# A change to a kernel

A Trainium2 kernel in raw Bass. Each change is traced through the code before it is run; then its result is given, and at the end why.

## The inputs

From the reference program:

~~~python
kernel_name = 'mk_seq_preln_d2_jaxref_r8_1499e8'
~~~

The reference program's inputs, by name, type and shape:

~~~text
L0_attn_hidden_states: float32 [4, 1024, 128]
L0_attn_wq: float32 [128, 128]
L0_attn_bq: float32 [128]
L0_attn_wk: float32 [128, 128]
L0_attn_bk: float32 [128]
L0_attn_wv: float32 [128, 128]
L0_attn_bv: float32 [128]
L0_attn_wo: float32 [128, 128]
L0_attn_bo: float32 [128]
L0_attn_wfq: float32 [128, 128]
L0_attn_bfq: float32 [128]
L0_attn_wfg: float32 [128, 128]
L0_attn_bfg: float32 [128]
L0_attn_up: float32 [16, 1, 8]
L0_attn_uz: float32 [16, 1, 8]
L0_ffn_gate_w: float32 [64, 128]
L0_ffn_gate_b: float32 [64]
L0_ffn_w1: float32 [64, 88, 128]
L0_ffn_w2: float32 [64, 128, 88]
L0_ffn_w3: float32 [64, 88, 128]
L0_ffn_ws1: float32 [176, 128]
L0_ffn_ws2: float32 [128, 176]
L0_ffn_ws3: float32 [176, 128]
L1_attn_ln1_g: float32 [128]
L1_attn_ln1_b: float32 [128]
L1_attn_wq: float32 [128, 128]
L1_attn_wk: float32 [128, 128]
L1_attn_wv: float32 [128, 128]
L1_attn_wo: float32 [128, 128]
L1_attn_bo: float32 [128]
L1_attn_ln2_g: float32 [128]
L1_attn_ln2_b: float32 [128]
L1_attn_w_ff1: float32 [128, 512]
L1_attn_b_ff1: float32 [512]
L1_attn_w_ff2: float32 [512, 128]
L1_attn_b_ff2: float32 [128]
L1_attn_w_d: float32 [128, 128]
L1_attn_b_d: float32 [128]
L1_ffn_router_w: float32 [8, 128]
L1_ffn_gate_w: float32 [8, 128, 256]
L1_ffn_gate_b: float32 [8, 256]
L1_ffn_up_w: float32 [8, 128, 256]
L1_ffn_up_b: float32 [8, 256]
L1_ffn_down_w: float32 [8, 256, 128]
L1_ffn_down_b: float32 [8, 128]
~~~

## The kernel

This version passes the check below. Parts that the changes do not touch are left out, as marked.

~~~python
from contextlib import ExitStack
import concourse.bass as bass
from concourse import mybir
F32 = mybir.dt.float32
F32R = mybir.dt.float32r
BF16 = mybir.dt.bfloat16
I32 = mybir.dt.int32
U32 = mybir.dt.uint32
ALU = mybir.AluOpType
ACT = mybir.ActivationFunctionType
X_AXIS = mybir.AxisListType.X
P = 128
D = 128
B, S = 4, 1024
NT = B * S // P
TB = S // P
H0, DH0 = 16, 8
GH = 4
NG = H0 // GH
R = 32
EPS = 1e-5
START = 1
def stand_alone(eng):
    eng.nop(nofuse=True)
class Steps:
    def __init__(self, eng, sem, base=0, alone=False):
        self.eng, self.sem, self.base, self.alone, self.n = eng, sem, base, alone, 0
    def done(self, ins):
        ins.then_inc(self.sem, 1)
        self.n += 1
    def settle(self):
        self.eng.wait_ge(self.sem, self.base + self.n)
        if self.alone:
            stand_alone(self.eng)
    def do(self, ins):
        self.done(ins)
        self.settle()
def project_batches(nc, t, sem, ps):
    ctx = ExitStack()
    with ctx:
        def sb(name, shape, dt=F32):
            return ctx.enter_context(nc.sbuf_tensor(name, shape, dt))
# ... lines 43 to 51 left out
        half = sb("half", [P, TB])
# ... lines 53 to 58 left out
        ez = sb("ez", [P, TB, 2, H0])
        g1 = sb("g1", [P, TB, 2, H0])
        g2 = sb("g2", [P, TB, H0])
        g3 = sb("g3", [P, TB, H0])
        X, qkv, gco = t["X"], t["qkv"], t["gco"]
        loaded, st_own, own, rst, trd, turned, xts, act, pe = (sem("p1_" + n) for n in (
            "loaded", "stat_steps", "dve_steps", "rstd_ready", "xn_ready", "xn_turned", "xn_copied",
            "act_steps", "pe_steps"))
        tok, evac = sem("p1_qkv_ready"), sem("p1_qkv_taken")
        halfs = sem("p1_half_ready")
        block = ctx.enter_context(nc.Block())
        @block.sync
        def _(sp):
            for b in range(B):
                sp.dma_start(X[:, b * TB:(b + 1) * TB, :],
                             t["x"][b].rearrange("(t p) d -> p t d", p=P)).then_inc(loaded, 16)
            for i, n in enumerate(("wq", "wk", "wv")):
                sp.dma_start(wqkv[:, i * D:(i + 1) * D], t[n]).then_inc(loaded, 16)
# ... lines 77 to 89 stand in the diff
        def batches(eng, body):
            body(0, True, False)
            with eng.Fori(1, B - 1) as b:
                body(b, False, False)
# ... lines 94 to 106 stand in the diff
            s0 = Steps(dve, own)
            for i in range(2):
                s0.done(dve.tensor_scalar(upz[:, i, :], hmask[:], cols[:, 3 + i:4 + i], None, ALU.mult))
            s0.do(dve.tensor_tensor(cbias[:, 0:1], cols[:, 1:2], cols[:, 2:3], ALU.add))
            def statistics(b):
                s = Steps(dve, st_own, b * STAT_STEPS, alone=True)
                for i in range(TB):
                    s.done(dve.bn_stats(stats[:, i, :], X[:, b * TB + i, :]))
                s.settle()
                for i in range(TB):
# ... lines 117 to 119 left out
                assert s.n == STAT_STEPS
            def normalise(b):
                dve.wait_ge(rst, b + 1)
                for i in range(TB):
                    last = dve.tensor_scalar(xn[:, i, :], X[:, b * TB + i, :], mv[:, i, 0:1],
                                             rstd[:, i:i + 1], ALU.subtract, ALU.mult)
                last.then_inc(trd, 1)
            def body(b, first, last):
                s = Steps(dve, own, 3 + b * DVE_STEPS, alone=True)
                dve.wait_ge(act, b * ACT_STEPS + 2)
                s.do(dve.reduce_sum(glo[:, 0:1], qT[:], X_AXIS))
                s.do(dve.tensor_scalar(glo[:, 1:2], glo[:, 0:1], 1.0 / S, None, ALU.mult))
# ... lines 132 to 135 left out
                for i in range(TB):
                    dve.wait_ge(tok, b * TB + i + 1)
                    dve.tensor_tensor(qkv[:, b * TB + i, :], ps[4 + i % 2][:, 0:3 * D], biases[:],
                                      ALU.add).then_inc(evac, 1)
# ... lines 140 to 144 left out
                s.do(dve.tensor_scalar(g2[:], g2[:], float(S), -float(S // 2), ALU.mult, ALU.add))
                s.do(dve.tensor_tensor(g3[:], g1[:, :, 1, :], g1[:, :, 1, :], ALU.mult))
                s.done(dve.tensor_scalar(gco[:, bass.ds(b * TB, TB), 0, :], g3[:], -2.0 / S ** 2, None,
                                         ALU.mult))
                s.do(dve.scalar_tensor_tensor(out=gco[:, bass.ds(b * TB, TB), 1, :], in0=g3[:],
                                              scalar=4.0 / S ** 2, in1=g2[:], op0=ALU.mult, op1=ALU.mult))
                assert s.n == DVE_STEPS, s.n
# ... lines 152 to 155 left out
        def _(a):
            a.wait_ge(loaded, N_LOADED)
            def turned_rows(b):
                a.wait_ge(turned, b + 1)
                a.activation(xT[:], t["tp"][:], ACT.Copy).then_inc(xts, 1)
            def body(b, first, last):
                s = Steps(a, act, b * ACT_STEPS)
# ... lines 163 to 167 left out
                a.wait_ge(own, 3 + b * DVE_STEPS + 3)
# ... lines 169 to 171 left out
                a.wait_ge(own, 3 + b * DVE_STEPS)
# ... lines 173 to 175 left out
                assert s.n == ACT_STEPS
# ... lines 177 to 181 left out
        def _(e):
            e.wait_ge(loaded, N_LOADED)
# ... lines 184 to 188 left out
            def tokens(b, tiles, first):
                for i in tiles:
                    if i >= 2 or not first:
                        e.wait_ge(evac, b * TB + i - 1)
                    e.matmul(ps[4 + i % 2][:, 0:3 * D], xT[:, i * P:(i + 1) * P], wqkv[:],
                             start=True, stop=True).then_inc(tok, 1)
            def body(b, first, last_batch):
# ... lines 196 to 201 left out
                e.wait_ge(own, 3 + b * DVE_STEPS + 2)
# ... lines 203 to 205 left out
                                    start=True, stop=True)
                last.then_inc(pe, 1)
                tokens(b, range(2, 6), first)
                e.wait_ge(act, b * ACT_STEPS + 4)
                for i in range(TB):
                    last = e.matmul(ps[7][:, i * 2 * H0:(i + 1) * 2 * H0], cT[:, i * P:(i + 1) * P],
                                    upz[:].rearrange("p a h -> p (a h)"), start=True, stop=True)
                last.then_inc(pe, 1)
                tokens(b, range(6, TB), first)
                if not last_batch:
# ... lines 216 to 224 stand in the diff
    t["zeros"] = sb("zeros", [P, 512])
    t["qscale"] = sb("qscale", [P, TB])
    t["cleared"] = [(f32(t["qrow"][:]), 0.0), (t["qscale"][:], DH0 ** -0.5), (f32(t["mrow"][:]), 0.0),
                    (t["zeros"][:], 0.0), *((v[:], 0.0) for v in t["vaug"]),
                    *((f32(k[:]), 0.0) for k in t["kT"])]
def attend(nc, t, sem, ps):
    ctx = ExitStack()
    with ctx:
        def sb(name, shape, dt=F32):
            return ctx.enter_context(nc.sbuf_tensor(name, shape, dt))
        STEPS = 16
# ... lines 236 to 258 stand in the diff
            return [(at + c * apart, kind, u, c) for c in range(2)]
        def maxima(at, u):
            return [(at + (2 * j + c) * 0.225, "X", u, (j // TB, j % TB, c))
                    for j in range(GH * TB) for c in range(2)]\
                + halves(at + 14.8, "M", u)
        FIRST = sorted(halves(0, "Q", 0) + halves(0, "K", 0) + maxima(0.1, 0) + halves(8.2, "Q", 1, 1)
                       + halves(10.2, "K", 1, 1), key=lambda x: x[0])
        def batch_events(last):
            out = []
            for g in range(NG):
                k = g * STEPS
                if not (last and g + 1 == NG):
                    out += maxima(k + 0.1, g + 1)
                if not (last and g + 2 >= NG):
# ... lines 273 to 276 left out
            return sorted(out, key=lambda x: x[0]) + [(BS + 1, "C", 2 * NG - 1, None)]
# ... lines 278 to 280 left out
        assert NE % NB == 0
        class Events:
            def __init__(self, events, b=None):
                self.events, self.follows = events, b is not None
                self.base = 0 if b is None else NF + b * NE
                self.dve_base = 0 if b is None else NFD + b * NED
            def passed(self, n):
                return self.base + n
            def bank(self, n):
                return tp[(n + (NF if self.follows else 0)) % NB]
            def emptied(self, n):
                return START + self.dve_base + by_dve(self.events[:n])
        @block.sync
        def _(sp):
# ... lines 295 to 328 stand in the diff
                if u >= 2:
# ... lines 330 to 356 stand in the diff
                    stand_alone(pool)
                    for h in range(GH):
# ... lines 359 to 367 stand in the diff
                    spread(b, u)
            for u in range(2, NG):
                build(B - 1, u)
                spread(B - 1, u)
        @block.tensor
        def _(e):
            def turned(b, kind, u, c):
                return START + (b * NG + u) * 4 + (2 if kind == "K" else 0) + c + 1
            def event(b, ev, n):
                _, kind, u, at = ev.events[n]
                bank = ev.bank(n)
                if n < NB:
                    if ev.follows:
                        e.wait_ge(tp_free, ev.emptied(0))
                        e.wait_ge(qk_copied, START + (b * NG + 2) * 4)
                elif ev.events[n - NB][1] in "QK":
                    e.wait_ge(qk_copied, turned(b, *ev.events[n - NB][1:]))
                else:
                    e.wait_ge(tp_free, ev.emptied(n - NB + 1))
                if kind == "C":
                    e.wait_ge(half_copied, START + b * 2 * NG + u + 1)
                    for i in range(4):
                        last = e.transpose(bank[:, i * P:(i + 1) * P], ctxT[u % 2][:, i * P:(i + 1) * P],
                                           t["ident"][:])
                elif kind == "X":
                    h, i, c = at
                    if (h, i, c) == (0, 0, 0):
                        e.wait_ge(qk_copied, START + (b * NG + u) * 4 + 2)
                        e.wait_ge(k_spread, START + (b * NG + u + 1) * 2 * GH)
                    last = e.matmul(bank[:], qT[u % NG][:, i * P:(i + 1) * P],
                                    kT[u % NG][:, h, c * 512:(c + 1) * 512], start=True, stop=True)
                else:
# ... lines 400 to 406 stand in the diff
                                           f32(src[:, 4 * at + i, :, :]).rearrange("p h r -> p (h r)"),
                                           t["ident"][:])
                last.then_inc(tp_full, 1)
            def score_step(b, n):
                g, hf, kt, pair = n // 32, n // 16 % 2, n // 2 % 8, n % 2
                if n:
                    e.wait_ge(p_ready, START + b * 2 * BS + max(n - 1, 0))
                for j in range(2):
                    h = 2 * pair + j
                    last = e.matmul(scores[:, n % 2, j, :],
                                    kT[g][:, h, kt * P:(kt + 1) * P], qT[g][:, hf * QH:(hf + 1) * QH],
                                    start=True, stop=True)
                last.then_inc(s_ready, 1)
            def values_step(b, k):
                g, hf, kt = k // STEPS, k // 8 % 2, k % 8
                e.wait_ge(p_ready, START + b * 2 * BS + 2 * k + 2)
                if kt == 0:
                    e.wait_ge(half_copied, START + b * 2 * NG + 2 * g + hf)
                for h in range(GH):
                    last = e.matmul(ctxp[h * R:(h + 1) * R, :], vaug[g][:, kt, h, :],
                                    probs[:, (2 * k + h // 2) % 4, h % 2, :],
                                    start=(kt == 0), stop=(kt == 7))
                last.then_inc(pv_done, 1)
            def batch(b, last):
                ev = Events(batch_events(last), b)
                seen = [0]
                def events_to(place):
                    while seen[0] < len(ev.events) and ev.events[seen[0]][0] < place:
                        event(b, ev, seen[0])
                        seen[0] += 1
                for k in range(BS + 1):
                    if k < BS:
                        if k % STEPS == 0:
                            m = [x[1:3] for x in ev.events].index(("M", k // STEPS)) + 2 if k else 0
                            e.wait_ge(tp_free, ev.emptied(m))
# ... lines 442 to 451 left out
                event(0, first, n)
            with e.Fori(0, B - 1) as b:
                batch(b, False)
            batch(B - 1, True)
        @block.scalar
        def _(a):
            def operands(b, ev, n):
                _, kind, u, c = ev.events[n]
                bank, half = ev.bank(n), slice(c * 512, (c + 1) * 512)
                a.wait_ge(tp_full, START + ev.passed(n) + 1)
# ... lines 462 to 467 stand in the diff
            def context(b, u):
                a.wait_ge(pv_done, START + b * BS + 8 * (u + 1))
                a.activation(ctxT[u % 2][:], ctxp[:], ACT.Copy).then_inc(half_copied, 1)
            def batch(b, last):
                ev = Events(batch_events(last), b)
                turns = [n for n, x in enumerate(ev.events) if x[1] in "QK"]
                for n in range(2 * BS):
                    a.wait_ge(s_ready, b * 2 * BS + n + 1)
                    if n % 2 == 0:
                        a.wait_ge(pv_done, START + b * BS + max(n // 2 - 1, 0))
                    a.activation(probs[:, n % 4, :, :], scores[:, n % 2, :, :], ACT.Exp)\
                        .then_inc(p_ready, 1)
                    while turns and ev.events[turns[0]][0] < n // 2 + (1 if n % 2 else 0.3):
                        operands(b, ev, turns.pop(0))
                    if n % 2 and n // 2 % 8 == 0 and n > 1:
                        context(b, n // 16 - 1)
                context(b, 2 * NG - 1)
# ... lines 485 to 488 left out
            with a.Fori(0, B - 1) as b:
                batch(b, False)
            batch(B - 1, True)
        @block.vector
        def _(dve):
            def event(b, ev, n):
                _, kind, u, at = ev.events[n]
                bank = ev.bank(n)
                if kind in "QK":
                    return
                if kind == "M":
                    if at == 0:
                        dve.wait_ge(tp_free, ev.emptied(n))
                        s = Steps(dve, dve_own, (b * NG + u) * M_STEPS)
                        s.do(dve.tensor_tensor(rowmax[:], mx[:, :, :, 0], mx[:, :, :, 1], ALU.max))
                        s.do(dve.tensor_copy(mrow[:, :, :, 30], rowmax[:]))
                        s.do(dve.tensor_tensor(mrow[:, :, :, 31], rowmax[:], f32(mrow[:, :, :, 30]),
                                               ALU.subtract))
                        assert s.n == M_STEPS
                dve.wait_ge(tp_full, START + ev.passed(n) + 1)
                if kind == "C":
                    v = bank[:].rearrange("p (i h r) -> p i h r", i=4, h=GH)
                    dve.reciprocal(rden[:, u % 2], v[:, :, :, DH0]).then_inc(dve_c, 1)
                    dve.wait_ge(dve_c, b * 2 * NG + u + 1)
                    g, hf = u // 2, u % 2
                    o = att[:, bass.ds(b * TB + 4 * hf, 4), g * R:(g + 1) * R]\
                        .rearrange("p i (h d) -> p i h d", h=GH)
                    dve.tensor_tensor(o, v[:, :, :, 0:DH0],
                                      rden[:, u % 2].unsqueeze(3).broadcast_to([P, 4, GH, DH0]),
                                      ALU.mult).then_inc(tp_free, 1)
                elif kind == "X":
                    h, i, c = at
                    dve.reduce_max(mx[:, i, h, c:c + 1], bank[:], X_AXIS).then_inc(tp_free, 1)
                else:
                    q = qT[u % NG][:, at * 512:(at + 1) * 512]
                    dve.tensor_tensor(q, f32(q), bank[:], ALU.add).then_inc(tp_free, 1)
            def batch(b, last):
                ev = Events(batch_events(last), b)
                for n in range(len(ev.events)):
                    event(b, ev, n)
# ... lines 529 to 531 left out
            with dve.Fori(0, B - 1) as b:
                batch(b, False)
            batch(B - 1, True)
# ... lines 535 to 539 left out
N_TOK = B * S
def chunks(eng, body):
    body(0, 0, True, False)
    with eng.Fori(0, NC // 2 - 1) as c2:
        for i in range(2):
            body(2 * c2 + 1 + i, (1 + i) % 2, False, False)
    body(NC - 1, 1, False, True)
def normalise_chunk(dve, out, src, mv, c):
    for k in range(CH):
        tile = c * CH + k
        last = dve.tensor_scalar(out[:, k, :], src[:, tile, :], mv[:, 0, bass.ds(tile, 1)],
                                 mv[:, 1, bass.ds(tile, 1)], ALU.subtract, ALU.mult)
    return last
def finish_stats(dve, s, stats, mv, tmp, n):
    s.done(dve.tensor_tensor(mv[:, 0, :], stats[:, :, 1], stats[:, :, 4], ALU.add))
    s.done(dve.tensor_tensor(tmp[:, 0, :], stats[:, :, 1], stats[:, :, 4], ALU.subtract))
    s.do(dve.tensor_tensor(tmp[:, 1, :], stats[:, :, 2], stats[:, :, 5], ALU.add))
# ... lines 557 to 562 left out
def output_projection(nc, t, sem, ps):
    ctx = ExitStack()
    with ctx:
        def sb(name, shape, dt=F32):
            return ctx.enter_context(nc.sbuf_tensor(name, shape, dt))
# ... lines 568 to 570 left out
        stats, tmp = sb("stats3", [P, NT, 6]), sb("tmp3", [P, 2, NT])
        X, att, mv = t["X"], t["att"], t["mv"]
        loaded, biased, taken, turned, turned_sb, proj, added, own, varr = (sem("p3_" + n) for n in (
# ... lines 574 to 577 left out
        def _(sp):
            for counter in (turned, added):
                sp.sem_inc(counter, START)
            sp.dma_start(wo[:], t["wo"]).then_inc(loaded, 16)
            sp.dma_start(bo[:], t["bo"].partition_broadcast(P)).then_inc(loaded, 16)
        @block.gpsimd
        def _(pool):
            pool.wait_ge(loaded, 32)
            with pool.Fori(0, NC) as c:
                pool.tensor_tensor(X[:, bass.ds(c * CH, CH), :], X[:, bass.ds(c * CH, CH), :],
                                   bo[:].unsqueeze(1).broadcast_to([P, CH, D]), ALU.add).then_inc(biased, 1)
            pool.wait_ge(own, STATS_STEPS)
# ... lines 590 to 592 left out
        def _(a):
            with a.Fori(0, NC // 2) as c2:
                for i in range(2):
                    c = 2 * c2 + i
                    a.wait_ge(turned, START + c)
                    a.activation(ctile[:, i, :, :], att[:, bass.ds(c * CH, CH), :], ACT.Copy).then_inc(taken, 1)
                    a.wait_ge(turned, START + c + 1)
                    a.activation(cT[:, i, :], ps[i][:], ACT.Copy).then_inc(turned_sb, 1)
        @block.tensor
        def _(e):
            e.wait_ge(loaded, 32)
# ... lines 604 to 631 left out
def gate_and_shared(nc, t, sem, ps):
    ctx = ExitStack()
    with ctx:
        def sb(name, shape, dt=F32):
            return ctx.enter_context(nc.sbuf_tensor(name, shape, dt))
# ... lines 637 to 651 left out
        (loaded, norm, turned, turned_sb, up, sil, hrd, down, gat, ex, own, kt, stored, ysum) = (
            sem("p4_" + n) for n in ("loaded", "x_normed", "turned", "turned_copied", "up_done", "silu_done",
# ... lines 654 to 657 left out
        DVE_STEPS = 9 + 3 * CH
        FIRST = 2
        @block.sync
        def _(sp):
            for counter in (stored, hrd, ysum, kt, t["keys_in"]):
                sp.sem_inc(counter, START)
            for dst, src in ((gw[:], "gate_wT"), (ws1[:], "ws1T"), (ws3[:], "ws3T"), (ws2[:], "ws2T"),
                             (tokv[:], "tokv")):
                sp.dma_start(dst, t[src]).then_inc(loaded, 16)
            sp.dma_start(gb[:], t["gate_b0"].partition_broadcast(P)).then_inc(loaded, 16)
            with sp.Fori(0, NC // 2) as c2:
                for i in range(2):
                    c = 2 * c2 + i
                    sp.wait_ge(own, FIRST + (c + 1) * DVE_STEPS)
# ... lines 672 to 674 left out
        def _(a):
            def exponentials(c, i):
                a.wait_ge(own, FIRST + c * DVE_STEPS + 2)
# ... lines 678 to 687 left out
        def _(e):
            e.wait_ge(loaded, 16 * 6)
# ... lines 690 to 694 left out
            def gate(c, i, first=False):
                e.wait_ge(turned_sb, c + 1)
                if not first:
                    e.wait_ge(own, FIRST + (c - 1) * DVE_STEPS + 2)
# ... lines 699 to 703 left out
            def turn_keys(c):
                e.wait_ge(own, FIRST + (c + 1) * DVE_STEPS)
# ... lines 706 to 741 left out
        def _(dve):
            dve.wait_ge(loaded, 16 * 6)
# ... lines 744 to 783 left out
            def hidden(c, i):
                dve.wait_ge(sil, c + 1)
                dve.tensor_tensor(hid[:, i, :], silu[:], t["bank45"][0:I0, :], ALU.mult).then_inc(hrd, 1)
# ... lines 787 to 814 left out
def pick_slots(nc, t, sem, ps):
    ctx = ExitStack()
    with ctx:
        def sb(name, shape, dt=F32):
            return ctx.enter_context(nc.sbuf_tensor(name, shape, dt))
        half = N_TOK // 2
# ... lines 821 to 827 left out
        own, turned = sem("p5_dve_steps"), sem("p5_turned")
# ... lines 829 to 852 left out
        def _(e):
            e.wait_ge(own, t["pick_steps"] - 5)
            e.transpose(ps[0][0:CAP, 0:E0], found[:], t["ident"][0:E0, 0:E0]).then_inc(turned, 1)
def routed_experts(nc, t, sem, ps):
    ctx = ExitStack()
    with ctx:
        def sb(name, shape, dt=F32):
            return ctx.enter_context(nc.sbuf_tensor(name, shape, dt))
        GT = 4
        NGR = E0 // 2 // GT
        EG = 2 * GT
# ... lines 864 to 875 left out
        (w13, wd, ixr, dxr, gth, turned, turned_sb, up, sil, hrd, down, own, sct, freed, yrd) = (
            sem("p6_" + n) for n in (
                "up_weights", "down_weights", "index_ready", "target_ready", "gathered", "turned", "turned_copied", "up_done",
                "silu_done", "hidden_ready", "down_done", "dve_steps", "scattered", "scatter_over",
                "y_ready"))
        block = ctx.enter_context(nc.Block())
        DVE_STEPS = EG + 4
# ... lines 883 to 892 left out
        def _(sp):
            for counter in (up, down, yrd, hrd, freed):
                sp.sem_inc(counter, START)
            with sp.Fori(0, NGR // 2) as g2:
                for i in range(2):
                    g = 2 * g2 + i
                    sp.wait_ge(up, START + g)
                    sp.dma_start(w1[:, i, :], t["w1T"][:, bass.ds(g * EG * I0, EG * I0)]).then_inc(w13, 16)
                    sp.dma_start(w3[:, i, :], t["w3T"][:, bass.ds(g * EG * I0, EG * I0)]).then_inc(w13, 16)
                    sp.wait_ge(down, START + g)
                    sp.dma_start(w2[:, i, :], t["w2T"][:, bass.ds(g * EG * D, EG * D)]).then_inc(wd, 16)
        @block.gpsimd
        def _(pool):
            def gather(g, i, before):
                if before:
                    pool.wait_ge(gth, g * 16 * GT)
                if before >= 2:
                    pool.wait_ge(turned, g - 1)
                    pool.wait_ge(own, (g - 1) * DVE_STEPS)
                stand_alone(pool)
                pool.tensor_copy(sidx[i][:], gidx[:, bass.ds(g * GT, GT)]).then_inc(ixr, 1)
# ... lines 914 to 920 left out
            def scatter(g, i, before):
                if before:
                    pool.wait_ge(sct, g * 16 * GT)
                pool.sem_inc(freed, 1)
                pool.wait_ge(own, (g + 1) * DVE_STEPS)
                stand_alone(pool)
                pool.tensor_copy(didx[i][:], dst[:, bass.ds(g * GT, GT)]).then_inc(dxr, 1)
# ... lines 928 to 985 left out
        def _(dve):
# ... lines 987 to 1010 left out
            def results(g, i):
                dve.wait_ge(freed, START + g)
                dve.wait_ge(down, START + g + 1)
                dve.tensor_tensor(yo[i][:], ps[3][:].rearrange("p (k d) -> p k d", k=GT),
                                  sr[:, i, :, 0].unsqueeze(2).broadcast_to([P, GT, D]),
                                  ALU.mult).then_inc(yrd, 1)
            def body(g, i, before, last):
                dve.wait_ge(sil, g + 1)
                dve.tensor_tensor(hid[:, i, :], silu[:], ps[2][0:I0, :], ALU.mult).then_inc(hrd, 1)
# ... lines 1020 to 1033 left out
def rstd_of(pool, t, own, steps, ready):
    pool.wait_ge(own, steps)
    pool.tensor_tensor(t["mv"][:, 1, :], t["mv"][:, 1, :], t["neg_half"][:, 0:NT], ALU.pow).then_inc(ready, 1)
def expert_weights(nc, t, sb, sem):
# ... lines 1038 to 1042 left out
    w["loaded"], w["split_high"], w["split"] = (sem("w7_" + n) for n in ("loaded", "high_parts", "low_parts"))
    def load(sp):
        for dst, n in (("gate7", "gate_w1"), ("up7", "up_w1")):
            sp.dma_start(w[dst][:], t[n].rearrange("e d f -> d e f")).then_inc(w["loaded"], 16)
        sp.dma_start(w["down7"][:].rearrange("p e n d -> p (e n) d"),
                     t["down_w1"].rearrange("e (n p) d -> p (e n) d", p=P)).then_inc(w["loaded"], 16)
    def split(pool):
        pool.wait_ge(w["loaded"], 48)
# ... lines 1051 to 1059 left out
def combine(nc, t, sem, ps):
    ctx = ExitStack()
    with ctx:
        def sb(name, shape, dt=F32):
            return ctx.enter_context(nc.sbuf_tensor(name, shape, dt))
        YB = 4
        yk = sb("yk", [P, YB, CH, K0 * D])
        ysum = sb("ysumt", [P, CH, D])
        stats, tmp = sb("stats7", [P, NT, 6]), sb("tmp7", [P, 2, NT])
        X, XO, mv = t["X"], t["XO"], t["mv"]
        ld = [sem(f"p7_rows_loaded_{i}") for i in range(YB)]
        summed, added, stat, own, var1, nrm = (sem("p7_" + n) for n in (
# ... lines 1072 to 1075 left out
        def _(sp):
            sp.sem_inc(summed, START)
            def load(c, i):
                sp.dma_start(yk[:, i, :, :], y[c]).then_inc(ld[i], 16)
# ... lines 1080 to 1093 left out
        def _(dve):
            with dve.Fori(0, NC // YB) as c4:
                for i in range(YB):
                    c = YB * c4 + i
                    dve.wait_ge(ld[i], (c4 + 1) * 16)
# ... lines 1099 to 1111 left out
            with dve.Fori(0, NC) as c:
                normalise_chunk(dve, XO[:, bass.ds(c * CH, CH), :], X, mv, c).then_inc(nrm, 1)
# ... lines 1114 to 1118 left out
def linear_attention(nc, t, sem, ps):
    ctx = ExitStack()
    with ctx:
        def sb(name, shape, dt=F32):
            return ctx.enter_context(nc.sbuf_tensor(name, shape, dt))
# ... lines 1124 to 1131 left out
        kT, ke = sb("k1T", [P, N_TOK]), sb("k1e", [P, S])
# ... lines 1133 to 1139 left out
        stats, tmp = sb("stats8", [P, NT, 6]), sb("tmp8", [P, 2, NT])
        XO, mv = t["XO"], t["mv"]
        ld, nrm, biased, stat, rst, own2, q_own, k_own, added = (sem("p8_" + n) for n in (
# ... lines 1143 to 1158 left out
        def _(sp):
            for counter in (k_copied, v_copied, q_copied, added):
                sp.sem_inc(counter, START)
            for dst, n in ((wk[:], "l1_wk"), (wqv[:, 0:D], "l1_wq"), (wqv[:, D:2 * D], "l1_wv"),
                           (wo[:], "l1_wo"), (block32[:], "block32")):
                sp.dma_start(dst, t[n]).then_inc(ld, 16)
            sp.dma_start(bo[:], t["l1_bo"].partition_broadcast(P)).then_inc(ld, 16)
            for i, n in enumerate(("ln1_g", "ln1_b")):
                sp.dma_start(lncol[:, i:i + 1], t[n].rearrange("(p a) -> p a", a=1)).then_inc(ld, 16)
        LOADED = 16 * 8
        @block.gpsimd
        def _(pool):
            t["w7"]["do_split"](pool)
            pool.wait_ge(ld, LOADED)
# ... lines 1173 to 1180 left out
        def _(e):
            e.wait_ge(ld, LOADED)
# ... lines 1183 to 1253 left out
        def _(a):
            a.wait_ge(ld, LOADED)
# ... lines 1256 to 1259 left out
            def copy_k(c):
                a.wait_ge(kmm, c + 1)
                a.activation(kT[:, bass.ds(c * W, W)], ps[1][:], ACT.Copy).then_inc(k_copied, 1)
# ... lines 1263 to 1270 left out
            def copy_q(c):
                a.wait_ge(q_turned, c + 1)
                a.activation(qT[:, bass.ds(c * W, W)], ps[4][:], ACT.Copy).then_inc(q_copied, 1)
# ... lines 1274 to 1281 left out
            def copy_applied(b):
                a.wait_ge(applied, b + 1)
                a.activation(aT[:], t["bank67"], ACT.Copy).then_inc(a_copied, 1)
# ... lines 1285 to 1307 left out
        def _(dve):
            dve.wait_ge(ld, LOADED)
# ... lines 1310 to 1382 left out
def feed_forward(nc, t, sem, ps):
    ctx = ExitStack()
    with ctx:
        def sb(name, shape, dt=F32):
            return ctx.enter_context(nc.sbuf_tensor(name, shape, dt))
# ... lines 1388 to 1395 left out
        stats, tmp = sb("stats9", [P, NT, 6]), sb("tmp9", [P, 2, NT])
        X, XO, mv = t["X"], t["XO"], t["mv"]
        ld, nrm, turned, hts, f1, gl, f2, ysum, yturned, yts, d1, xs, stat, own, rst, yb_r, xb_r = (
# ... lines 1399 to 1404 left out
        def _(sp):
            for counter in (ysum, yts, xs, gl, f2, turned, yturned):
                sp.sem_inc(counter, START)
            for dst, n in ((wf1[:], "w_ff1"), (wd[:], "w_d")):
                sp.dma_start(dst, t[n]).then_inc(ld, 16)
            sp.dma_start(wf2[:], t["w_ff2"].rearrange("(f p) d -> p f d", p=P)).then_inc(ld, 16)
            sp.dma_start(bf1[:], t["b_ff1"]).then_inc(ld, 16)
            sp.dma_start(bf2[:], t["b_ff2"].partition_broadcast(P)).then_inc(ld, 16)
            sp.dma_start(bd[:], t["b_d"].partition_broadcast(P)).then_inc(ld, 16)
            for i, n in enumerate(("ln2_g", "ln2_b")):
                sp.dma_start(lncol[:, i:i + 1], t[n].rearrange("(p a) -> p a", a=1)).then_inc(ld, 16)
        LOADED = 16 * 8
        @block.gpsimd
        def _(pool):
            pool.wait_ge(ld, LOADED)
            with pool.Fori(0, NC // 2) as c2:
                for i in range(2):
# ... lines 1422 to 1424 left out
                    pool.tensor_tensor(yb[:, i, :, :], XO[:, cs, :],
                                       bf2[:].unsqueeze(1).broadcast_to([P, CH, D]), ALU.add).then_inc(yb_r, 1)
                    pool.tensor_tensor(X[:, cs, :], X[:, cs, :],
                                       bd[:].unsqueeze(1).broadcast_to([P, CH, D]), ALU.add).then_inc(xb_r, 1)
# ... lines 1429 to 1431 left out
        def _(e):
            e.wait_ge(ld, LOADED)
# ... lines 1434 to 1476 left out
        def _(a):
            a.wait_ge(ld, LOADED)
# ... lines 1479 to 1482 left out
            def turned_sums(c):
                a.wait_ge(yturned, START + c + 1)
                a.activation(yT[:], ps[6][:], ACT.Copy).then_inc(yts, 1)
# ... lines 1486 to 1530 left out
def experts_of_two(nc, t, sem, ps):
    ctx = ExitStack()
    with ctx:
        def sb(name, shape, dt=F32):
            return ctx.enter_context(nc.sbuf_tensor(name, shape, dt))
# ... lines 1536 to 1551 left out
        ld, nrm, turned, xts, xls, own, ex, rt, pt, ptr, db, ini, gu, sl, hd, dn, ac, st = (
# ... lines 1553 to 1557 left out
        DVE_STEPS = 12 + 2 * CH
# ... lines 1559 to 1562 left out
        def _(sp):
            for counter in (hd, turned, st, ac, ini, rt):
                sp.sem_inc(counter, START)
            sp.dma_start(rw[:], t["router_wT"]).then_inc(ld, 16)
            for dst, n in ((bg, "gate_b1"), (bu, "up_b1")):
                sp.dma_start(dst[:].rearrange("p e n -> p (e n)"), t[n]).then_inc(ld, 16)
            sp.dma_start(bdn[:], t["down_b1"]).then_inc(ld, 16)
# ... lines 1570 to 1577 left out
        def _(e):
            e.wait_ge(ld, LOADED)
# ... lines 1580 to 1591 left out
            def turn_weights(c, i):
                e.wait_ge(own, (c + 1) * DVE_STEPS)
# ... lines 1594 to 1644 left out
        def _(a):
            a.wait_ge(ld, LOADED)
            def turned_rows(c, i):
                a.wait_ge(turned, START + c + 1)
                a.wait_ge(rt, START + c)
                a.activation(xT[:], ps[0][:], ACT.Copy).then_inc(xts, 1)
                a.activation(xh[:, i, :], ps[0][:], ACT.Copy).then_inc(xts, 1)
            def exponentials(c):
                a.wait_ge(own, c * DVE_STEPS + 2)
# ... lines 1654 to 1669 left out
        def _(dve):
            dve.wait_ge(ld, LOADED)
            def bc(ap):
                return ap.unsqueeze(2).broadcast_to([P, CH, E1])
            def route(c, i, u, first=False):
                at = {1: 0, 4: 0, 6: 0, 9: 2, 10: 5, 11: 5 + CH, 12: 7 + CH, 13: 8 + 2 * CH}
                s = Steps(dve, own, c * DVE_STEPS + at.get(u, 0), alone=True)
# ... lines 1677 to 1679 left out
                elif u == 4:
                    dve.wait_ge(xts, 2 * c + 2)
                    dve.tensor_tensor(xl[:, i, :], xT[:], xh[:, i, :].bitcast(F32), ALU.subtract)\
                        .then_inc(xls, 1)
                elif u == 6:
# ... lines 1685 to 1687 left out
                    s.do(dve.tensor_tensor(sc[:], lg, bc(mx[:]), ALU.subtract))
                elif u == 9:
# ... lines 1690 to 1692 left out
                    s.do(dve.tensor_tensor(prob[:], prob[:], bc(mx[:]), ALU.mult))
                elif u == 10:
                    for k in range(CH):
                        s.done(dve.max(top[:, k, :], prob[:, k, :]))
                    s.settle()
# ... lines 1698 to 1700 left out
                elif u == 12:
# ... lines 1702 to 1704 left out
                    s.settle()
                elif u == 13:
                    s.done(dve.tensor_tensor(rep[:], rep[:], prob[:], ALU.not_equal))
                    s.do(dve.reciprocal(mx[:], mx[:]))
                    s.do(dve.tensor_tensor(pw[:, i, :, :], prob[:], rep[:], ALU.mult))
                    s.do(dve.tensor_tensor(pw[:, i, :, :], pw[:, i, :, :], bc(mx[:]), ALU.mult))
# ... lines 1711 to 1713 left out
                elif u == 15:
# ... lines 1715 to 1717 left out
                    dve.tensor_tensor(acc[:, i, :, :], X[:, bass.ds(c * CH, CH), :],
                                      ps[0][:].rearrange("p (k d) -> p k d", k=CH),
                                      ALU.add).then_inc(ini, 1)
            def add_expert(c, i, x):
                dve.wait_ge(dn, c * E1 + x + 1)
                for k in range(CH):
# ... lines 1724 to 1727 left out
                    dve.scalar_tensor_tensor(out=acc[:, i, k, :], in0=ps[7][:, k * D:(k + 1) * D],
                                             scalar=pw[:, i, k, x:x + 1], in1=acc[:, i, k, :],
                                             op0=ALU.mult, op1=ALU.add).then_inc(ac, 1)
            def body(c, i, first, last_chunk):
                for x in range(E1):
                    for n in range(NF):
                        u = x * NF + n
                        dve.wait_ge(sl, c * UN + u + 1)
                        dve.scalar_tensor_tensor(out=hid[:, x % 2, n, :], in0=ps[3 + 2 * (u % 2)][:],
                                                 scalar=bu[:, x, n:n + 1], in1=sil[:, u % 2, :],
                                                 op0=ALU.add, op1=ALU.mult).then_inc(hd, 1)
# ... lines 1739 to 1749 left out
def network(nc, t):
    with ExitStack() as ctx:
        def sb(name, shape, dt=F32, c=ctx):
            return c.enter_context(nc.sbuf_tensor(name, shape, dt))
        def sem(name):
            return ctx.enter_context(nc.semaphore(name))
        psum = ctx.enter_context(nc.psum_tensor("psum", [P, 4096], F32))
        ps = [psum[:, i * 512:(i + 1) * 512] for i in range(8)]
        t["tp"] = t["bank01"] = psum[:, 0:1024]
        t["bank67"] = psum[:, 3072:4096]
        t["bank23"], t["bank45"] = psum[:, 1024:2048], psum[:, 2048:3072]
        t["scores"] = psum[:, 0:2048].rearrange("p (a b c) -> p a b c", a=2, b=2)
        ident = sb("ident", [P, P])
# ... lines 1763 to 1768 stand in the diff
            @block.sync
            def _(sp):
                sp.dma_start(ident[:], t["ident"]).then_inc(consts, 16)
                sp.wait_ge(consts, 16)
            @block.gpsimd
            def _(pool):
                pool.memset(t["neg_half"][:], -0.5)
        t["ident"] = ident
        with ExitStack() as c:
            t["qkv"] = sb("qkv", [P, NT, 3 * D], F32, c)
            t["att"] = t["qkv"][:, :, 0:D]
            with ExitStack() as c2:
                t["gco"] = sb("gco", [P, NT, 2, H0], F32, c2)
                attention_buffers(t, lambda n, shape, dt=F32: sb(n, shape, dt, c2))
                project_batches(nc, t, sem, ps)
                attend(nc, t, sem, ps)
            output_projection(nc, t, sem, ps)
        with ExitStack() as c:
            for n, dt in (("slotv", F32), ("tok", F32), ("full", F32), ("gidx", I32)):
                t[n] = sb(n, [P, E0 // 2], dt, c)
            with ExitStack() as c2:
                t["keys"] = sb("keys", [E0, N_TOK], F32, c2)
                gate_and_shared(nc, t, sem, ps)
                pick_slots(nc, t, sem, ps)
            routed_experts(nc, t, sem, ps)
        t["XO"] = sb("XO", [P, NT, D])
        t["w7"] = expert_weights(nc, t, sb, sem)
# ... lines 1796 to 1799 left out
def constants(np):
# ... lines 1801 to 1804 left out
    part = np.arange(P)
    return {
        "ident": np.eye(P, dtype=np.float32),
        "kconst": np.ascontiguousarray(krows.reshape(TB, P, 8).transpose(1, 0, 2).astype(np.float32)),
        "hmask": (part[:, None] // DH0 == np.arange(H0)[None]).astype(np.float32),
        "block32": (part[:, None] // DH1 == part[None] // DH1).astype(np.float32),
        "tokv": (N_TOK - P * np.arange(NT)[None] - part[:, None]).astype(np.float32),
    }
def kernel(**inputs):
# ... lines 1814 to 1841 left out
    t = {n[3:]: nc.dram_tensor(n, v.shape, F32, kind="ExternalInput").ap() for n, v in arrays.items()}
    t["out"] = nc.dram_tensor("out", (B, S, D), F32, kind="ExternalOutput").ap()
# ... lines 1844 to 1848 left out
~~~

## The check

Each version is built for the chip and then run in the instruction-level simulator with its race detector on. The run must end, and the outputs must be finite and agree with the reference within bounds. A version can fail by a data race, a semaphore race, a deadlock, NaN or inf, wrong values, a read of memory that it has not written, or a refusal by the build. The simulator fills memory that was never written with NaN and refuses most reads of bytes that still belong to an earlier tile. The race detector takes semaphore waits and drains, with what follows from them, as order. Queue order serves between TensorE's matmuls and transposes, except in the row-tile case below; on another engine it does not order a compute instruction's write after an earlier compute instruction's read, whatever the distance. It also counts as data races, when nothing orders them, two engines on one PSUM bank and 32-partition quadrant, reads included; two matmuls from different row tiles of one tiling mode into one bank and quadrant; and two Pool instructions in which different Q7 cores both read or both write the same 16 partitions, the cores being counted from each operand's start partition. A wait on an engine's compute instruction covers its earlier compute instructions. Most reads of SBUF or PSUM bytes last written under another tensor's name are refused, padding included.

## Change 1, to the kernel above

~~~diff
--- before.py
+++ after.py
@@ -77,13 +77,14 @@
             sp.dma_start(wfq[:], t["wfq"]).then_inc(loaded, 16)
             sp.dma_start(wfg[:], t["wfg"]).then_inc(loaded, 16)
             sp.dma_start(hmask[:], t["hmask"]).then_inc(loaded, 16)
+            sp.dma_start(t["kconst_sb"][:], t["kconst"]).then_inc(loaded, 16)
             for i, n in enumerate(("bq", "bk", "bv")):
                 sp.dma_start(biases[:, i * D:(i + 1) * D],
                              t[n].partition_broadcast(P)).then_inc(loaded, 16)
             for i, n in enumerate(("bq", "bfq", "bfg", "up", "uz")):
                 v = t[n] if n[0] == "b" else t[n].rearrange("h a d -> (h a d)")
                 sp.dma_start(cols[:, i:i + 1], v.rearrange("(p a) -> p a", a=1)).then_inc(loaded, 16)
-        N_LOADED = 16 * (B + 3 + 3 + 3 + 5)
+        N_LOADED = 16 * (B + 3 + 3 + 1 + 3 + 5)
         STAT_STEPS, DVE_STEPS = TB + 2, 9
         ACT_STEPS = 2 + 2 + 1
         PE_STEPS = 4
@@ -94,13 +95,23 @@
             body(B - 1, False, True)
         @block.gpsimd
         def _(pool):
+            pool.wait_ge(loaded, N_LOADED)
             pool.memset(half[:], -0.5).then_inc(halfs, 1)
             pool.wait_ge(halfs, 1)
             with pool.Fori(0, B) as b:
                 pool.wait_ge(st_own, (b + 1) * STAT_STEPS)
                 pool.tensor_tensor(rstd[:], rstd[:], half[:], ALU.pow).then_inc(rst, 1)
             for buf, value in t["cleared"]:
-                pool.memset(buf, value)
+                pool.memset(buf, value).then_inc(halfs, 1)
+            pool.wait_ge(halfs, 1 + len(t["cleared"]))
+            for v in t["vaug"]:
+                pool.memset(v[:, :, :, DH0:DH0 + 1], 1.0).then_inc(halfs, 1)
+            for h in range(GH):
+                pool.tensor_copy(t["krow"][:, :, h, 24:32], t["kconst_sb"][:]).then_inc(halfs, 1)
+            pool.wait_ge(halfs, 1 + len(t["cleared"]) + NG + GH)
+            pool.wait_ge(evac, TB)
+            pool.wait_ge(own, 3 + DVE_STEPS)
+            build_rows(pool, t, slice(0, TB), 0, Steps(pool, t["rows_steps"]))
         @block.vector
         def _(dve):
             dve.wait_ge(loaded, N_LOADED)
@@ -216,9 +227,38 @@
                     turn(b + 1)
             turn(0)
             batches(e, body)
+POOL_STEPS = 14
+def build_rows(pool, t, tiles, g, s):
+    f32 = lambda ap: ap.bitcast(F32)
+    qkv, gco, scaled = t["qkv"], t["gco"], t["scaled"]
+    q, k, v = t["qrow"], t["krow"], t["vaug"][g]
+    part = lambda w: qkv[:, tiles, w * D + g * R:w * D + (g + 1) * R].rearrange("p t (h d) -> p t h d", h=GH)
+    co = lambda w: gco[:, tiles, w, g * GH:(g + 1) * GH]
+    tmp = scaled[:].rearrange("p t (h d) -> p t h d", h=GH)
+    s.done(pool.tensor_tensor(scaled[:], qkv[:, tiles, g * R:(g + 1) * R],
+                              t["qscale"][:].unsqueeze(2).broadcast_to([P, TB, R]), ALU.mult))
+    s.done(pool.tensor_copy(k[:, :, :, 0:8], part(1)))
+    s.done(pool.tensor_copy(q[:, :, :, 24], co(0)))
+    s.done(pool.tensor_copy(q[:, :, :, 28], co(1)))
+    s.done(pool.tensor_copy(v[:, :, :, 0:DH0], part(2)))
+    s.settle()
+    s.done(pool.tensor_copy(q[:, :, :, 0:8], tmp))
+    s.done(pool.tensor_copy(k[:, :, :, 16:24], f32(k[:, :, :, 0:8])))
+    s.done(pool.tensor_tensor(k[:, :, :, 8:16], part(1), f32(k[:, :, :, 0:8]), ALU.subtract))
+    s.done(pool.tensor_copy(q[:, :, :, 25], f32(q[:, :, :, 24])))
+    s.done(pool.tensor_tensor(q[:, :, :, 26], co(0), f32(q[:, :, :, 24]), ALU.subtract))
+    s.settle()
+    s.done(pool.tensor_copy(q[:, :, :, 27], f32(q[:, :, :, 26])))
+    s.done(pool.tensor_tensor(q[:, :, :, 29], co(1), f32(q[:, :, :, 28]), ALU.subtract))
+    s.done(pool.tensor_copy(q[:, :, :, 8:16], f32(q[:, :, :, 0:8])))
+    s.done(pool.tensor_tensor(q[:, :, :, 16:24], tmp, f32(q[:, :, :, 0:8]), ALU.subtract))
+    assert s.n == POOL_STEPS, s.n
 def attention_buffers(t, sb):
     f32 = lambda ap: ap.bitcast(F32)
     t["qrow"] = sb("qrow", [P, TB, GH, R], F32R)
+    t["krow"] = sb("krow", [P, TB, GH, R], F32R)
+    t["kconst_sb"] = sb("kconst", [P, TB, 8])
+    t["scaled"] = sb("scaled", [P, TB, R])
     t["vaug"] = [sb(f"vaug{i}", [P, TB, GH, R]) for i in range(NG)]
     t["kT"] = [sb(f"akT{i}", [P, GH, S], F32R) for i in range(NG)]
     t["mrow"] = sb("mrow", [P, TB, GH, R], F32R)
@@ -236,23 +276,20 @@
         BS = NG * STEPS
         QH = S // 2
         NB = 3
-        krow = sb("krow", [P, TB, GH, R], F32R)
         qT = [sb(f"aqT{i}", [P, S], F32R) for i in range(NG)]
         kstage = sb("kstage", [P, 2, 512])
         probs = sb("probs", [P, 4, 2, QH])
         mx, rowmax = sb("mx", [P, TB, GH, 2]), sb("rowmax", [P, TB, GH])
-        scaled = sb("scaled", [P, TB, R])
-        kconst = sb("kconst", [P, TB, 8])
         ctxT = [sb(f"ctxT{i}", [P, QH]) for i in range(2)]
         rden = sb("rden", [P, 2, 4, GH])
         qkv, gco, att = t["qkv"], t["gco"], t["att"]
-        qrow, vaug, kT, mrow, zeros, qscale = (t[n] for n in ("qrow", "vaug", "kT", "mrow", "zeros",
-                                                              "qscale"))
+        qrow, krow, vaug, kT, mrow, zeros = (t[n] for n in ("qrow", "krow", "vaug", "kT", "mrow", "zeros"))
+        pool_own = t["rows_steps"]
         scores, ctxp, tp = t["scores"], ps[4], [ps[5], ps[6], ps[7]]
         f32 = lambda ap: ap.bitcast(F32)
-        (ld, pool_own, s_ready, p_ready, pv_done, half_copied,
+        (s_ready, p_ready, pv_done, half_copied,
          tp_full, tp_free, qk_copied, k_spread, dve_own, dve_c, zeroed) = (sem("p2_" + n) for n in (
-             "loaded", "pool_steps", "scores_ready", "probs_ready", "pv_done", "half_copied",
+             "scores_ready", "probs_ready", "pv_done", "half_copied",
              "tp_full", "tp_free", "operands_copied", "keys_spread", "dve_steps", "den_ready",  "rows_zeroed"))
         block = ctx.enter_context(nc.Block())
         def halves(at, kind, u, apart=0):
@@ -295,34 +332,17 @@
             for counter in (tp_full, pv_done, tp_free, p_ready, half_copied, qk_copied,
                             k_spread):
                 sp.sem_inc(counter, START)
-            sp.dma_start(kconst[:], t["kconst"]).then_inc(ld, 16)
             rows = t["ybuf"].rearrange("(p n) d -> p (n d)", p=P)
             n = rows.shape[1] // zeros.shape[1]
             for i in range(n):
                 sp.dma_start(rows[:, bass.ts(i, zeros.shape[1])], zeros[:]).then_inc(zeroed, 16)
             sp.wait_ge(zeroed, 16 * n)
-        POOL_STEPS = 14
         M_STEPS = 3
-        POOL_FIRST = GH + NG
         @block.gpsimd
         def _(pool):
-            pool.wait_ge(ld, 16)
-            s = Steps(pool, pool_own)
-            for h in range(GH):
-                s.done(pool.tensor_copy(krow[:, :, h, 24:32], kconst[:]))
-            for v in vaug:
-                s.done(pool.memset(v[:, :, :, DH0:DH0 + 1], 1.0))
-            s.settle()
-            assert s.n == POOL_FIRST
             def build(b, u):
-                g = u % NG
                 unit = b * NG + u
-                s = Steps(pool, pool_own, POOL_FIRST + unit * POOL_STEPS, alone=True)
-                tiles = bass.ds((b + u // NG) * TB, TB)
-                part = lambda w: qkv[:, tiles, w * D + g * R:w * D + (g + 1) * R]\
-                    .rearrange("p t (h d) -> p t h d", h=GH)
-                co = lambda w: gco[:, tiles, w, g * GH:(g + 1) * GH]
-                tmp = scaled[:].rearrange("p t (h d) -> p t h d", h=GH)
+                s = Steps(pool, pool_own, unit * POOL_STEPS, alone=True)
                 s.settle()
                 if u == 1:
                     pool.wait_ge(qk_copied, START + 4)
@@ -330,27 +350,9 @@
                     pool.wait_ge(dve_own, M_STEPS * (unit - 1))
                     pool.wait_ge(pv_done, START + (b * NG + max(u - NG + 1, 0)) * STEPS)
                     stand_alone(pool)
-                q, k, v = qrow, krow, vaug[g]
-                s.done(pool.tensor_tensor(scaled[:], qkv[:, tiles, g * R:(g + 1) * R],
-                                          qscale[:].unsqueeze(2).broadcast_to([P, TB, R]), ALU.mult))
-                s.done(pool.tensor_copy(k[:, :, :, 0:8], part(1)))
-                s.done(pool.tensor_copy(q[:, :, :, 24], co(0)))
-                s.done(pool.tensor_copy(q[:, :, :, 28], co(1)))
-                s.done(pool.tensor_copy(v[:, :, :, 0:DH0], part(2)))
-                s.settle()
-                s.done(pool.tensor_copy(q[:, :, :, 0:8], tmp))
-                s.done(pool.tensor_copy(k[:, :, :, 16:24], f32(k[:, :, :, 0:8])))
-                s.done(pool.tensor_tensor(k[:, :, :, 8:16], part(1), f32(k[:, :, :, 0:8]), ALU.subtract))
-                s.done(pool.tensor_copy(q[:, :, :, 25], f32(q[:, :, :, 24])))
-                s.done(pool.tensor_tensor(q[:, :, :, 26], co(0), f32(q[:, :, :, 24]), ALU.subtract))
-                s.settle()
-                s.done(pool.tensor_copy(q[:, :, :, 27], f32(q[:, :, :, 26])))
-                s.done(pool.tensor_tensor(q[:, :, :, 29], co(1), f32(q[:, :, :, 28]), ALU.subtract))
-                s.done(pool.tensor_copy(q[:, :, :, 8:16], f32(q[:, :, :, 0:8])))
-                s.done(pool.tensor_tensor(q[:, :, :, 16:24], tmp, f32(q[:, :, :, 0:8]), ALU.subtract))
-                assert s.n == POOL_STEPS, s.n
+                build_rows(pool, t, bass.ds((b + u // NG) * TB, TB), u % NG, s)
             def spread(b, u):
-                pool.wait_ge(pool_own, POOL_FIRST + (b * NG + u + 1) * POOL_STEPS)
+                pool.wait_ge(pool_own, (b * NG + u + 1) * POOL_STEPS)
                 s = Steps(pool, k_spread, START + (b * NG + u) * 2 * GH, alone=True)
                 for c in range(2):
                     pool.wait_ge(qk_copied, START + (b * NG + u) * 4 + 2 + c + 1)
@@ -359,9 +361,8 @@
                         r = slice(h * R, (h + 1) * R)
                         s.done(pool.tensor_copy(kT[u % NG][r, h, c * 512:(c + 1) * 512], kstage[r, c, :]))
                     s.settle()
-            for u in range(2):
-                build(0, u)
-                spread(0, u)
+            build(0, 1)
+            spread(0, 1)
             with pool.Fori(0, B - 1) as b:
                 for u in range(2, NG + 2):
                     build(b, u)
@@ -400,7 +401,7 @@
                     if kind == "M":
                         e.wait_ge(dve_own, (b * NG + u + 1) * M_STEPS)
                     else:
-                        e.wait_ge(pool_own, POOL_FIRST + (b * NG + u + 1) * POOL_STEPS)
+                        e.wait_ge(pool_own, (b * NG + u + 1) * POOL_STEPS)
                     src = {"Q": qrow, "K": krow, "M": mrow}[kind]
                     for i in range(4):
                         last = e.transpose(bank[:, i * P:(i + 1) * P],
@@ -462,6 +463,10 @@
                 if kind == "Q":
                     last = a.activation(qT[u % NG][:, half], bank[:], ACT.Copy)
                 else:
+                    if not ev.follows and u == 0:
+                        for h in range(GH):
+                            r = slice(h * R, (h + 1) * R)
+                            a.activation(kT[0][r, h, half], bank[r, :], ACT.Copy).then_inc(k_spread, 1)
                     a.wait_ge(k_spread, START + (b * NG + u) * 2 * GH)
                     last = a.activation(kstage[:, c, :], bank[:], ACT.Copy)
                 last.then_inc(qk_copied, 1)
@@ -1763,6 +1768,7 @@
         t["X"] = sb("X", [P, NT, D])
         t["mv"] = sb("mv_all", [P, 2, NT])
         t["neg_half"] = sb("neg_half", [P, NT])
+        t["rows_steps"] = sem("rows_built")
         t["stat_sem"], t["keys_in"] = sem("p3_stats"), sem("p4_keys_in")
         consts = sem("constants")
         with nc.Block() as block:
~~~

### Trace

1. The diff, hunk by hunk.
 - project_batches sync: one more DMA, `kconst_sb`, on `loaded`; `N_LOADED` gains one term.
 - project_batches Pool: a wait on `loaded`; clears count on `halfs`; the ones column of `vaug`; `krow` columns 24:32; waits on `evac` and `own`; `build_rows` for unit 0 on `rows_steps`.
 - `build_rows` moves to module level. `krow`, `kconst_sb` and `scaled` move to `attention_buffers`.
 - attend: `pool_own` becomes `t["rows_steps"]`; semaphore `ld` disappears.
 - attend sync: the `kconst` DMA goes. attend Pool: `pool.wait_ge(ld, 16)`, the `krow` and `vaug` fills and unit 0's build and spread go; bases lose `POOL_FIRST`.
 - PE: the `pool_own` wait loses `POOL_FIRST`.
 - ACT: for unit 0, four copies per half go straight from the bank to `kT[0]`, each incrementing `k_spread`.
 - network: semaphore `rows_built`.

2. `N_LOADED`. The printed DMAs are 4 for x, 3 weights, wfq, wfg and hmask (3), kconst (1), 3 biases and 5 columns: 19. The formula gives 4+3+3+1+3+5 = 19. The count agrees.

3. Phase 1 Pool, `halfs`. The first memset gives 1. `len(cleared)` is 4 + 4 + 4 = 12, so the wait is 13, reached only when all clears are done. Then 4 ones-column memsets and 4 `krow` copies follow, and `1 + 12 + 4 + 4` = 21. The only incrementer is Pool, and each wait takes the full total, so no subset can meet it. The copies read `kconst_sb` after `loaded` reaches its full total. The skill's GPSIMD page says consecutive Pool instructions are no barrier between Q7 cores; every operand here starts at partition 0, so each core keeps its own 16 partitions, and the waits separate clear from refill.

4. Does unit 0's build read finished rows? `qkv` tiles 0 to 7 come from DVE with `.then_inc(evac, 1)`, and `evac` ≥ 8 covers them. `gco` for batch 0 is written by the last two of DVE's 9 steps; `own` starts its batch counts at 3, so `3 + DVE_STEPS` = 12 covers both. Later batches write tiles 8 and up. The Pool's earlier loop still serves every `rst` before these waits, so DVE is not held by them. No cycle.

5. Inside `build_rows`: 5 steps, settle at 5, 5 steps, settle at 10, 4 more, total 14. Reads of `scaled`, k 0:8, q 24 and q 28 follow the first settle, and q 26 and q 0:8 follow the second. `rows_steps` leaves phase 1 at 14 for one unit.

6. attend bases. Unit 1 builds with base 14 and settles at 14. `spread(0, 1)` waits (0+1+1)*14 = 28. PE for unit 0 waits 14, for unit 1, 28. For the last unit 15 the wait is 224 = 16*14. The counts agree. Note that the value 14 is already present when attend begins.

7. Unit 0's direct copies. For h = 2, r is partitions 64 to 95 in bank and destination alike; ACT may read PSUM and write SBUF. The off-diagonal blocks were zeroed in phase 1. Two halves times 4 heads give 8 increments, and PE's first score event waits `START + 8` = 9. `spread(0, 1)` has base 9 and ends at 17. Its increments follow unit 1's K copies, which wait `k_spread` ≥ 9. The totals agree.

8. Space: `krow` 4096 bytes, `kconst` 256 and `scaled` 1024 now live in phase 1 too, 5376 bytes per partition. attend, with qT at 16 KiB, probs at 16 KiB and more, is larger among the printed names. No reason for a refusal.

9. The removed waits. Before, SP ran `sp.sem_inc(counter, START)` for tp_full, pv_done, tp_free, p_ready, half_copied, qk_copied and k_spread, and only then issued the kconst DMA on `ld`. Pool waited for `ld`, and PE's first event waited for Pool's build. So all START increments preceded every PE, ACT and DVE increment of the same counters. Which line orders them now?

10. Tested on `tp_full`. `FIRST` begins with Q half 0, Q half 1, K half 0, K half 1, then X events. For n = 0, 1, 2 (n < NB = 3, `follows` false) PE has no bank wait, and its only wait is `pool_own` ≥ 14, already met from phase 1. So PE can run three events and increment `tp_full` with SP's START not yet issued. ACT's `a.wait_ge(tp_full, START + ev.passed(n) + 1)` for n = 0 is a wait for 2. It is met by SP's 1 plus PE's first, or by PE's first and second with SP's still outstanding. Different increments can meet the same wait.

11. Does a later line restore the order? PE's n = 3 waits `qk_copied` ≥ START + 1 = 2: SP's increment and ACT's first copy, or ACT's first two copies. The same ambiguity holds. SP's remaining DMA semaphore `zeroed` is waited on only by SP. Pool's first waits are `rows_steps` and `qk_copied`, neither from an SP DMA. The block boundary lies before SP's increments and so orders nothing after them. PE's, ACT's and DVE's left-out preambles are not printed; no shown line supplies the order.

12. `k_spread` has it more sharply. ACT issues four copies incrementing it, then waits `k_spread` ≥ START + 0 = 1. That wait is met by SP's START or by ACT's own first copy. SP's increment is the last in its list, and nothing relates it to ACT's copies.

13. Would data also go wrong? A missing START makes counts lower, so waits such as `k_spread` ≥ 9 still need all 9 increments. The values therefore probably stay right; the fault lies in the semaphore order, which the check counts.

14. Weighing. The arithmetic of the moved build, the new copies and the counters closes. What does not close is the loss of the `ld` chain, which alone in the printed lines put SP's START increments before the counters' other increments; it is met at attend's very first events on every schedule as missing order. The forecast is a semaphore race, with `tp_full`, `qk_copied` or `k_spread` as its place.

Verdict before the run: it fails with a semaphore race (chance of passing: 14 in 100).

### Result

The version failed with a semaphore race.

~~~text
SemaphoreRace: Activation (I-5194) waits for semaphore $120 p2_tp_full >= 2, which can be met by SP (I-814) (incremented it to 1), PE (I-1409) (incremented it to 2) and also by PE (I-1409) (incremented it to 2), PE (I-1414) (incremented it to 3), PE (I-1419) (incremented it to 4): on hardware the wait may pass after either.
~~~

## Trying a fix

Steps 9 and 10 found it. I-5194 is Activation's n = 0 wait, p2_tp_full >= 2: SP's I-814 plus PE's I-1409, or PE's I-1409, I-1414 and I-1419 reaching 2, 3 and 4. The repair must order every START increment before PE's first event.

~~~diff
--- before.py
+++ after.py
@@ -288,7 +288,7 @@
         scores, ctxp, tp = t["scores"], ps[4], [ps[5], ps[6], ps[7]]
         f32 = lambda ap: ap.bitcast(F32)
-        (s_ready, p_ready, pv_done, half_copied,
+        (started, s_ready, p_ready, pv_done, half_copied,
          tp_full, tp_free, qk_copied, k_spread, dve_own, dve_c, zeroed) = (sem("p2_" + n) for n in (
-             "scores_ready", "probs_ready", "pv_done", "half_copied",
+             "started", "scores_ready", "probs_ready", "pv_done", "half_copied",
              "tp_full", "tp_free", "operands_copied", "keys_spread", "dve_steps", "den_ready",  "rows_zeroed"))
         block = ctx.enter_context(nc.Block())
@@ -333,4 +333,5 @@
                             k_spread):
                 sp.sem_inc(counter, START)
+            sp.sem_inc(started, 1)
             rows = t["ybuf"].rearrange("(p n) d -> p (n d)", p=P)
             n = rows.shape[1] // zeros.shape[1]
@@ -373,4 +374,5 @@
         @block.tensor
         def _(e):
+            e.wait_ge(started, 1)
             def turned(b, kind, u, c):
                 return START + (b * NG + u) * 4 + (2 if kind == "K" else 0) + c + 1
~~~

SP raises `started` after all seven counters, and PE waits for it first. Activation's `qk_copied` and `k_spread` increments follow `tp_full`; Pool's follow `qk_copied`; DVE's follow PE. So START is counted first everywhere, and `k_spread` >= 1 is met by SP before Activation's copies. One semaphore replaces `ld`, with no new cycle. The risk is the left-out preambles or a second fault behind the first in the moved build; both look small. Chance of passing: 84 in 100.

The patched version passed the check.

The run confirms that one wait, `e.wait_ge(started, 1)`, removes the reported race and that no other check fails; it does not say whether the race could harm a chip, where the patched version was not run. The patch cures the fault. It gives up only PE's start before SP's increments and keeps the moved build. "Must" is too strong: here it is enough that a counter's `START` precedes that counter's other increments. The values 2, 3 and 4 include SP's 1; PE's three increments alone give 1, 2 and 3.

## Why change 1 failed

The deciding rule is the check's: an increment that a wait does not count must not be able to stand in for one that it counts; being ordered after the wait or after the increments that it counts rules that out. SP's `START` on `tp_full` had neither order beside PE's increments, so two different sets could meet ACT's wait. Before the change SP issued the `kconst` DMA on `ld` after its `START` increments; Pool waited for `ld` before unit 0's build, and PE for that build.

By the code's arithmetic only the checker objects: a late `START` leaves a count lower, so a wait passes later, never earlier, and SP's increments wait for nobody. A chip run of the failing version: not run.

The trace in hindsight. The forecast was right, by the right cause. Steps 9 and 10 decided it, and they hold. Step 10's "already met from phase 1" rests on the block's end joining the engines, which is not printed; the race stands without it, since Pool's build is not tied to SP's increments either. Step 11 left the unprinted preambles open; the result settles that they supply no order for `tp_full`.

The further places in steps 11 and 12, `qk_copied` and `k_spread`, were not reported. In the patched version PE waits for all seven increments before its first event, and ACT's and Pool's increments of those two follow PE's. ACT's own `k_spread` copies then stay uncounted by its wait for 1, but they come after the SP increment that the wait counts, which is safe.

To carry over. When a change moves a producer into an earlier phase and drops a DMA wait, list what that wait also ordered. Here it alone, among the printed lines, put one engine's starting increments of shared counters ahead of the other engines' increments.
